# A change to a kernel

A Trainium2 kernel in raw Bass. Each change is traced through the code before it is run; then its result is given, and at the end why.

## The inputs

From the reference program:

~~~python
kernel_name = 'mk_adj_resnorm_d1_adj_r2_4fba0b'
_drawn_inputs = setup_inputs
def setup_inputs(seed: int=0):
    np.random.seed(seed)
    _w = jnp.asarray
    def _rec_inputs():
        import jax
        import jax.numpy as jnp
        _gk = jax.random.key(seed)
        x = -0.001547 + 1.001 * jax.random.normal(jax.random.fold_in(_gk, 1), (2048, 64), jnp.float32)
        _w = (1.0 + jnp.arange(2048, dtype=jnp.float32)) ** (-0.5)
        _w = _w / _w.mean()
        _pij = jnp.clip(0.000976562 * _w[:, None] * _w[None, :], 0.0, 1.0)
        _a = jax.random.uniform(jax.random.fold_in(_gk, 2), (2048, 2048)) < _pij
        _a = jnp.logical_or(_a, jnp.eye(2048, dtype=bool))
        _af = _a.astype(jnp.float32)
        _af = _af * jax.random.uniform(jax.random.fold_in(_gk, 3), (2048, 2048), jnp.float32, 0.05, 1)
        adj = _af
        return (x, adj)
    x, adj = _rec_inputs()
    def _L0_gnn_setup():
        import jax, jax.numpy as jnp
        import numpy as np
        def _laplacian(A):
            d = jnp.sum(A, axis=-1)
            dinv = 1.0 / jnp.sqrt(d)
            return A * dinv[:, None] * dinv[None, :]
        def _poly(A, theta):
            t = jax.nn.sigmoid(theta)
            N = A.shape[-1]
            P = jnp.eye(N, dtype=A.dtype)
            seg = P
            for i in range(theta.shape[0]):
                seg = seg @ A
                P = P + seg * t[i]
            return P
        key = jax.random.key(seed)
        k1, k2, k3, k4 = jax.random.split(key, 4)
        N, DIN, DOUT, K_CHEB = (2048, 64, 64, 2)
        return {'x': jax.random.normal(k1, (N, DIN), dtype=jnp.float32), 'A': jax.random.uniform(k2, (N, N), dtype=jnp.float32), 'theta': jax.random.normal(k3, (K_CHEB,), dtype=jnp.float32), 'W': jax.random.normal(k4, (DOUT, DIN), dtype=jnp.float32) / np.float32(np.sqrt(DIN)), 'b': jnp.zeros((DOUT,), dtype=jnp.float32), 'k': 4}
    _L0_gnn_all = _L0_gnn_setup()
    _L0_gnn_in = {k: v for k, v in _L0_gnn_all.items() if k in ('theta', 'W', 'b')}
    del _L0_gnn_all
    return {'x': x, 'adj': adj, 'L0_gnn_theta': _L0_gnn_in['theta'], 'L0_gnn_W': _L0_gnn_in['W'], 'L0_gnn_b': _L0_gnn_in['b']}
def setup_inputs(seed=0):
    import zlib
    import numpy as np
    out = dict(_drawn_inputs(seed))
    spreads = {'L0_gnn_b': (0.0, 0.1)}
    factors = {'L0_gnn_theta': 64.0}
    for name, (base, spread) in spreads.items():
        noise = np.random.default_rng([zlib.crc32(name.encode()), seed]).standard_normal(out[name].shape)
        drawn = base * np.exp(spread * noise) if base else spread * noise
        out[name] = jnp.asarray(drawn.astype(out[name].dtype))
    for name, factor in factors.items():
        out[name] = (out[name] * factor).astype(out[name].dtype)
    return out
~~~

## The kernel

This version passes the check below. Parts that the changes do not touch are left out, as marked.

~~~python
import concourse.bass as bass
from concourse import mybir
from contextlib import ExitStack
def adjacency_resnorm(nc, x, adj, theta, W, b, out):
    fp32 = mybir.dt.float32
    fp16 = mybir.dt.float16
    bf16 = mybir.dt.bfloat16
    u32 = mybir.dt.uint32
    ALU = mybir.AluOpType
    ACT = mybir.ActivationFunctionType
    AX = mybir.AxisListType
    P = 128
    N = adj.shape[0]
    D = x.shape[1]
    T = N // P
    BANK = 512
    NB = N // BANK
    TOPK = 4
    EPS = 1e-5
    LISTS = 2
# ... lines 21 to 46 stand in the diff
        ident = sb("ident", [P, P])
        t0_ident = sb("t0_ident", [P, P])
        ones = sb("ones", [P, P])
        my_slot = sb("my_slot", [P, 2 * T])
        tile_base = sb("tile_base", [P, 2 * T])
        tile_row = sb("tile_row", [P, 2 * T])
# ... lines 53 to 56 left out
        prefix = sb("prefix", [P, 2, P + LOOK], fp16)
# ... lines 58 to 62 left out
        looked = sb("looked", [P, 2 * T, LOOK])
        local = sb("local", [P, 2 * T])
        signs = sb("signs", [P, 2 * T])
        node = sb("node", [P, 2 * T])
        node_at = sb("node_at", [P, 2 * T])
        lists = sb("lists", [P, T, 2, LISTS], u32)
        list_now = [sb(f"list_now{s}", [P, 2, LISTS], u32) for s in range(2)]
# ... lines 70 to 79 left out
        r2 = sb("r2", [P, T])
        d2 = sb("d2", [P, T])
        c = sb("c", [P, T])
        dc = sb("dc", [P, T])
        hs = sb("hs", [P, T, D])
# ... lines 85 to 92 stand in the diff
        idx = [sb(f"idx{s}", [P, 8], u32) for s in range(PICKS)]
        coef = [sb(f"coef{s}", [P, 8]) for s in range(PICKS)]
        picked = [sb(f"picked{s}", [P, TOPK, D]) for s in range(PICKS)]
        mean = sb("mean", [P, T])
# ... lines 97 to 108 stand in the diff
        pick_block = big[1][:, 0:2 * SLOTS].bitcast(fp16).rearrange("p (h r s) -> p h r s", h=2, r=2)
        sq = big[0][:, 0:T * D].rearrange("p (t f) -> p t f", t=T)
        ps = [ctx.enter_context(nc.psum_tensor(f"ps{s}", [P, N], fp32)) for s in range(2)]
        small_in = sem("small_in")
        consts = sem("consts")
        making = sem("making")
        t01_ready = sem("t01_ready")
        d2_ready = sem("d2_ready")
        x_turned = sem("x_turned")
        x_turned_out = sem("x_turned_out")
        xw_made = sem("xw_made")
# ... lines 120 to 136 stand in the diff
        mask_turned = sem("mask_turned")
        prefix_ready = sem("prefix_ready")
        start_made = sem("start_made")
        over_ready = sem("over_ready")
        over_made = sem("over_made")
        flag_ready = sem("flag_ready")
        blocks_ready = sem("blocks_ready")
        looked_made = sem("looked_made")
# ... lines 145 to 154 stand in the diff
        all_in = [sem(f"all_in{s}") for s in range(2)]
        all_scaled = sem("all_scaled")
        all_ready = sem("all_ready")
        own_scaled = sem("own_scaled")
        own_ready = sem("own_ready")
        b_made = sem("b_made")
        b_out = sem("b_out")
        pass1 = sem("pass1")
        pass2 = sem("pass2")
        g_scaled = sem("g_scaled")
        g_ready = sem("g_ready")
        top_ready = sem("top_ready")
        idx_ready = sem("idx_ready")
# ... lines 168 to 177 left out
        def tile_of(buffer3, t):
            return buffer3[:, bass.ds(t, 1), :].rearrange("p o f -> p (o f)")
        def overflow_flag(engine):
            engine.wait_ge(flag_ready, 1)
            return engine.value_load(flag[0:1, 0:1])
        block = ctx.enter_context(nc.Block())
# ... lines 184 to 223 stand in the diff
                        own_rows(s, 2 * i + s)
            with sp.Else():
                sp.wait_ge(lists_ready, 1)
                sp.wait_ge(counted, 2 * T)
# ... lines 228 to 233 stand in the diff
                with sp.Fori(1, T // 2) as i:
                    for s in range(2):
                        sp.wait_ge(b_made, 2 * i + s - 1)
                        all_rows(s, 2 * i + s)
            sp.wait_ge(finished, 1)
            sp.dma_start(out.rearrange("(p t) f -> p t f", t=T), hs[:, :, :]).then_inc(out_stored, 16)
            sp.wait_ge(out_stored, 16)
        @block.scalar
        def _(act):
            act.dma_start(hs[:, :, :], x.rearrange("(p t) f -> p t f", t=T)).then_inc(small_in, 16)
            act.dma_start(Ws[:, :], W).then_inc(small_in, 16)
            act.dma_start(t01[:, :], theta.rearrange("(o k) -> o k", o=1).to_broadcast([P, 2])).then_inc(small_in, 16)
# ... lines 246 to 288 stand in the diff
                edges(1, 1, 3)
                root_d2()
                with act.Fori(1, T // 2 - 1) as i:
                    for s in range(2):
                        take_b(s, 2 * i + s)
                        edges(s, i + 1, 2 * i + s + 2)
# ... lines 295 to 300 stand in the diff
                with act.Fori(1, T // 2) as i:
                    for s in range(2):
                        take_b(s, 2 * i + s)
            act.wait_ge(ln_var, 1)
            nc.scalar.activation(std[:, :], var[:, :], ACT.Sqrt).then_inc(ln_root, 1)
        @block.tensor
        def _(pe):
            pe.wait_ge(consts, 1)
            pe.wait_ge(small_in, 64)
# ... lines 310 to 345 stand in the diff
            pe.wait_ge(flag_ready, 1)
            for t in range(T):
# ... lines 348 to 354 stand in the diff
            for h in range(2):
# ... lines 356 to 362 stand in the diff
                    for q in range(LISTS):
                        at = (t * LISTS + q) * P
# ... lines 365 to 380 stand in the diff
                        if k:
                            mm = nc.tensor.matmul(ps[s][:, cols], edge[s][:, k - 1, :], rows[s][k - 1][:, cols],
                                                  start=False, stop=(k == LISTS), skip_group_check=True)
                        else:
                            mm = nc.tensor.matmul(ps[s][:, cols], own[s][:, :],
                                                  A[:, bass.ds(t, 1), cols].rearrange("p o k -> p (o k)"),
                                                  start=True, stop=False, skip_group_check=True)
# ... lines 388 to 396 stand in the diff
                    for m in range(NB):
                        cols = slice(m * BANK, (m + 1) * BANK)
                        mm = nc.tensor.matmul(ps[s][:, cols], all_edges[s][:, j, :], A[:, j, cols],
                                              start=(j == 0), stop=(j == T - 1), skip_group_check=True)
# ... lines 401 to 412 stand in the diff
                    for s in range(2):
                        product_of_all(s, 2 * i + s)
        @block.vector
        def _(dve):
            chain = [0]
            def done(ins):
                chain[0] += 1
                ins.then_inc(step, 1)
                dve.wait_ge(step, chain[0])
            dve.wait_ge(x_turned, 1)
            nc.vector.tensor_copy(xT[:, :, :], ps[0][0:D, :].rearrange("f (t p) -> f t p", t=T))
            nc.vector.tensor_copy(WT[:, :], ps[1][0:D, 0:D]).then_inc(x_turned_out, 1)
# ... lines 425 to 443 stand in the diff
                done(nc.vector.tensor_tensor(tmp2[:, :], tmp2[:, :], src[:, :], ALU.mult))
                done(nc.vector.tensor_scalar(tmp2[:, :], tmp2[:, :], -0.5, 1.5, ALU.mult, ALU.add))
                done(nc.vector.tensor_tensor(dst[:, :], tmp[:, :], tmp2[:, :], ALU.mult))
# ... lines 447 to 453 stand in the diff
            nc.vector.tensor_tensor(y2[:, :], y[:, :], y[:, :], ALU.mult).then_inc(col_ready, 1)
            dve.wait_ge(mask_turned, 1)
            for h in range(2):
                done(nc.vector.tensor_tensor_scan(out=prefix[:, h, 0:P], data0=ones[:, :], data1=ps[1][:, BANK + h * P:BANK + (h + 1) * P],
                                                  initial=0.0, op0=ALU.mult, op1=ALU.add))
            nc.vector.tensor_copy(count[:, :], prefix[:, :, P - 1]).then_inc(prefix_ready, 1)
            dve.wait_ge(t01_ready, 1)
            nc.vector.tensor_scalar(w[:, :], y2[:, :], t01[:, 1:2], None, ALU.mult).then_inc(w_ready, 1)
            dve.wait_ge(start_made, 1)
            done(nc.vector.tensor_copy(start[:, :], ps[1][:, 2 * BANK:2 * BANK + 2]))
            done(nc.vector.tensor_tensor(end[:, :], start[:, :], count[:, :], ALU.add))
            nc.vector.tensor_scalar(over[:, :], end[:, :], float(SLOTS), None, ALU.is_gt).then_inc(over_ready, 1)
            for h in range(2):
# ... lines 467 to 469 left out
                done(nc.vector.tensor_scalar(past[:, h, :], slot_no, end[:, h:h + 1], None, ALU.is_ge))
                done(nc.vector.scalar_tensor_tensor(out=inside[:, h, :], in0=slot_no, scalar=start[:, h:h + 1],
                                                    in1=past[:, h, :], op0=ALU.is_ge, op1=ALU.subtract))
                for r in range(2):
                    last = nc.vector.tensor_scalar(pick_block[:, h, r, :], inside[:, h, :], parity[:, r:r + 1], None, ALU.mult)
            last.then_inc(blocks_ready, 1)
            dve.wait_ge(over_made, 1)
# ... lines 477 to 506 stand in the diff
                    nc.vector.tensor_scalar(tmp[:, :], r1[:, :], t01[:, 0:1], None, ALU.mult).then_inc(col_ready, 1)
            dve.wait_ge(col_ready, 2)
            done(nc.vector.scalar_tensor_tensor(out=tmp2[:, :], in0=r2[:, :], scalar=t01[:, 1:2], in1=tmp[:, :], op0=ALU.mult, op1=ALU.add))
            done(nc.vector.tensor_tensor(tmp[:, :], tmp2[:, :], y[:, :], ALU.mult))
            done(nc.vector.tensor_scalar(d2[:, :], tmp[:, :], 1.0, None, ALU.add))
# ... lines 512 to 514 left out
            inverse_root(c, d2)
            done(nc.vector.tensor_tensor(c[:, :], c[:, :], y[:, :], ALU.mult))
            nc.vector.tensor_tensor(dc[:, :], c[:, :], d[:, :], ALU.mult).then_inc(col_ready, 1)
            dve.wait_ge(vec_spread[2], 16)
# ... lines 519 to 534 stand in the diff
                if g_tile is not None:
                    dve.wait_ge(g_ready, g_tile + 1)
                nc.vector.tensor_tensor(picked[r][:, :, :], picked[r][:, :, :], coef[r][:, 0:TOPK, None].to_broadcast([P, TOPK, D]),
                                        ALU.mult).then_inc(weighted, 1)
                dve.wait_ge(weighted, t + 1)
                nc.vector.tensor_tensor(picked[r][:, 0:2, :], picked[r][:, 0:2, :], picked[r][:, 2:4, :], ALU.add).then_inc(pairs, 1)
                dve.wait_ge(pairs, t + 1)
                nc.vector.tensor_tensor(picked[r][:, 0, :], picked[r][:, 0, :], picked[r][:, 1, :], ALU.add).then_inc(summed, 1)
                dve.wait_ge(summed, t + 1)
                nc.vector.tensor_tensor(tile_of(hs, t), tile_of(hs, t), picked[r][:, 0, :], ALU.add).then_inc(hs_ready, 1)
            for t in range(2):
                scale(t, t)
                dve.wait_ge(g_ready, t + 1)
                find(t, t, t)
            with dve.Fori(0, (T - 4) // PICKS) as i:
                for j in range(PICKS):
                    scale(j % 2, 4 * i + j + 2)
                    add_picked(j, i, 4 * i + j, 4 * i + j + 2)
                    find(j % 2, (j + 2) % PICKS, 4 * i + j + 2)
            for t in range(T - 2, T):
                scale(t % 2, t)
# ... lines 556 to 560 left out
            done(nc.vector.tensor_reduce(mean[:, :], hs[:, :, :], AX.X, ALU.add))
            done(nc.vector.tensor_scalar(mean[:, :], mean[:, :], 1.0 / D, None, ALU.mult))
            done(nc.vector.tensor_tensor(hs[:, :, :], hs[:, :, :], mean[:, :, None].to_broadcast([P, T, D]), ALU.subtract))
            done(nc.vector.tensor_tensor(sq, hs[:, :, :], hs[:, :, :], ALU.mult))
            done(nc.vector.tensor_reduce(var[:, :], sq, AX.X, ALU.add))
            nc.vector.tensor_scalar(var[:, :], var[:, :], 1.0 / D, EPS, ALU.mult, ALU.add).then_inc(ln_var, 1)
            dve.wait_ge(ln_root, 1)
            done(nc.vector.reciprocal(rstd[:, :], std[:, :]))
            nc.vector.tensor_tensor(hs[:, :, :], hs[:, :, :], rstd[:, :, None].to_broadcast([P, T, D]), ALU.mult).then_inc(finished, 1)
        @block.gpsimd
        def _(pool):
            made = [0]
            def const(ins):
                made[0] += 1
                ins.then_inc(making, 1)
                pool.wait_ge(making, made[0])
            def keep(buffer, pattern, base, per_partition, compare=ALU.is_ge):
                const(nc.gpsimd.affine_select(out=buffer, in_=buffer, compare_op=compare, fill=0.0, base=base,
                                              pattern=pattern, channel_multiplier=per_partition))
            const(nc.gpsimd.memset(ones[:, :], 1.0))
            nc.gpsimd.affine_select(out=ident[:, :], in_=ones[:, :], compare_op=ALU.is_equal, fill=0.0, base=0,
                                    pattern=[[-1, P]], channel_multiplier=1).then_inc(consts, 1)
            const(nc.gpsimd.memset(not_own, 1.0))
            keep(not_own, [[1, T], [-1, T]], 0, 0, ALU.not_equal)
            const(nc.gpsimd.memset(before, 1.0))
            keep(before, [[1, P]], -1, -1)
            keep(before, [[-T, HALF], [0, T]], 0, 1)
            const(nc.gpsimd.memset(par4[:, :, :], 1.0))
            keep(par4[:, :, :], [[-T, 2], [-2 * T, 4]], 0, 1)
            keep(par4[:, :, :], [[T, 2], [2 * T, 4]], T - 1, -1)
            const(nc.gpsimd.tensor_tensor(par4[:, :, 0:2], par4[:, :, 0:2], par4[:, :, 2:4], ALU.add))
            const(nc.gpsimd.tensor_tensor(parity[:, :], par4[:, :, 0], par4[:, :, 1], ALU.add))
            exact = dict(allow_small_or_imprecise_dtypes=True)
# ... lines 594 to 616 stand in the diff
            def gather(s, t):
                if not (isinstance(t, int) and t < 2):
                    pool.wait_ge(b_made, t - 1)
# ... lines 620 to 633 stand in the diff
                pool.wait_ge(own_scaled, t + 1)
                nc.gpsimd.tensor_tensor(own[s][:, :], own_raw[s][:, :], t0_ident[:, :], ALU.add).then_inc(own_ready, 1)
            def pick(r, t):
                if not (isinstance(t, int) and t < PICKS):
                    pool.wait_ge(hs_ready, t - PICKS + 1)
                pool.wait_ge(xw_stored, 16)
                pool.wait_ge(idx_ready, t + 1)
                pool.nop(nofuse=True)
                for m in range(TOPK):
                    pool.indirect_dma_start(out=picked[r][:, m, :], out_offset=None, in_=xw_dram,
                                            in_offset=bass.IndirectOffsetOnAxis(ap=idx[r][:, m:m + 1], axis=0)).then_inc(picks_in[r], 16)
            def weigh_all(s, n, t):
                pool.wait_ge(all_in[s], 16 * n + 16)
                nc.gpsimd.tensor_tensor(all_edges[s], all_edges[s], w[:, :, None].to_broadcast([P, T, P]), ALU.mult).then_inc(all_scaled, 1)
                pool.wait_ge(all_scaled, t + 1)
                nc.gpsimd.tensor_tensor(tile_of(all_edges[s], t), tile_of(all_edges[s], t), t0_ident[:, :], ALU.add).then_inc(all_ready, 1)
            overflow = overflow_flag(pool)
            with pool.If(overflow == 0):
# ... lines 652 to 656 left out
                with pool.Fori(1, T // PICKS - 1) as i:
# ... lines 658 to 662 left out
            with pool.Else():
# ... lines 664 to 667 left out
                with pool.Fori(1, T // PICKS - 1) as i:
# ... lines 669 to 676 left out
def kernel(**inputs):
# ... lines 678 to 683 left out
    for name in _INS:
        a = _np.ascontiguousarray(inputs[name])
        arrays[f"in_{name}_dram"] = a
        args.append(nc.dram_tensor(f"in_{name}_dram", a.shape, _mybir.dt.from_np(a.dtype), kind="ExternalInput").ap())
    out = nc.dram_tensor("out_0_dram", inputs["x"].shape, _mybir.dt.float32, kind="ExternalOutput").ap()
# ... lines 689 to 691 left out
~~~

## The check

Each version is built for the chip and then run in the instruction-level simulator with its race detector on. The run must end, and the outputs must be finite and agree with the reference within bounds. A version can fail by a data race, a semaphore race, a deadlock, NaN or inf, wrong values, a read of memory that it has not written, or a refusal by the build. The simulator fills memory that was never written with NaN and refuses most reads of bytes that still belong to an earlier tile.

## Change 1, to the kernel above

~~~diff
--- before.py
+++ after.py
@@ -21,26 +21,27 @@
     SLOTS = LISTS * P
     HALF = T // 2
     LOOK = 3
-    AT_RING = 4
+    STAGES = 4
     PICKS = 4
     AHEAD = 4
-    DIAG = 384
+    LOOKED_AT = 384
+    SUMS_AT = 3 * BANK
+    EARLY = 2
     with ExitStack() as ctx:
         def sb(name, shape, dt=fp32):
             return ctx.enter_context(nc.sbuf_tensor(name, shape, dt))
         def sem(name):
             return ctx.enter_context(nc.semaphore(name))
-        at_dram = nc.dram_tensor("at_dram", [T * N + 1, P], fp32, kind="Internal").ap()
+        at_dram = nc.dram_tensor("at_dram", [T * N + 1, P + 1], fp32, kind="Internal").ap()
         at_tiles = at_dram[0:T * N, :].rearrange("(t p j) i -> t p j i", t=T, j=T)
         xw_dram = nc.dram_tensor("xw_dram", [N, D], fp32, kind="Internal").ap()
-        w_dram = nc.dram_tensor("w_dram", [N, 1], fp32, kind="Internal").ap()
         vec_dram = [nc.dram_tensor(f"vec_dram{n}", [P, T], fp32, kind="Internal").ap() for n in range(3)]
         A = sb("A", [P, T, N])
-        big = [sb(f"big{n}", [P, N]) for n in range(6)]
-        stage = big[0:2]
-        at_stage = [big[2 + n][:, :].rearrange("p (j i) -> p j i", j=T) for n in range(AT_RING)]
+        big = [sb(f"big{n}", [P, N]) for n in range(STAGES)]
+        stage = big
         rows = [big[0:2], big[2:4]]
-        G = big[4:6]
+        at = [sb(f"at{s}", [P, T, P + 1]) for s in range(2)]
+        G = [at[s][:, :, :].rearrange("p j i -> p (j i)")[:, 0:N] for s in range(2)]
         all_edges = [big[2 * s][:, :].rearrange("p (j i) -> p j i", j=T) for s in range(2)]
         vec = sb("vec", [P, N])
         junk = sb("junk", [P, N], bf16)
@@ -85,8 +86,7 @@
         Ws = sb("Ws", [D, D])
         WT = sb("WT", [D, D])
         b_all = sb("b_all", [P, D])
-        edge = [sb(f"edge{s}", [P, LISTS, P]) for s in range(2)]
-        edge_w = [sb(f"edge_w{s}", [P, LISTS]) for s in range(2)]
+        edge = [sb(f"edge{s}", [P, LISTS, P + 1]) for s in range(2)]
         own_raw = [sb(f"own_raw{s}", [P, P]) for s in range(2)]
         own = [sb(f"own{s}", [P, P]) for s in range(2)]
         top = [sb(f"top{s}", [P, 8]) for s in range(PICKS)]
@@ -97,12 +97,12 @@
         var = sb("var", [P, T])
         std = sb("std", [P, T])
         rstd = sb("rstd", [P, T])
-        xT = big[5][0:D, :].rearrange("f (t p) -> f t p", t=T)
+        xT = G[1][0:D, :].rearrange("f (t p) -> f t p", t=T)
         xw = vec[:, 0:T * D].rearrange("p (t f) -> p t f", t=T)
         not_own = picked[0][:, :, :].rearrange("p m f -> p (m f)").rearrange("p (t j) -> p t j", t=T)
         before = picked[1][:, 0:2, :].rearrange("p m f -> p (m f)")
         slot_no = picked[2][:, :, :].rearrange("p m f -> p (m f)")
-        zero_row = own[0][0:1, :]
+        zero_row = picked[3][:, :, :].rearrange("p m f -> p (m f)")[0:1, 0:P + 1]
         mask = big[0][:, 0:T * T].rearrange("p (t j) -> p t j", t=T)
         past = big[0][:, BANK:BANK + 2 * SLOTS].rearrange("p (h s) -> p h s", h=2)
         inside = big[0][:, 2 * BANK:2 * BANK + 2 * SLOTS].rearrange("p (h s) -> p h s", h=2)
@@ -120,17 +120,17 @@
         xw_out = sem("xw_out")
         xw_stored = sem("xw_stored")
         zero_stored = sem("zero_stored")
-        loaded = [sem(f"loaded{s}") for s in range(2)]
+        loaded = [sem(f"loaded{s}") for s in range(STAGES)]
         resident = sem("resident")
         turned = sem("turned")
         turned_out = sem("turned_out")
         col_summed = sem("col_summed")
-        at_stored = [sem(f"at_stored{s}") for s in range(AT_RING)]
+        w_placed = sem("w_placed")
+        at_stored = [sem(f"at_stored{s}") for s in range(2)]
         rooted = sem("rooted")
         step = sem("step")
         col_ready = sem("col_ready")
         w_ready = sem("w_ready")
-        w_stored = sem("w_stored")
         vec_stored = [sem(f"vec_stored{n}") for n in range(3)]
         vec_spread = [sem(f"vec_spread{n}") for n in range(3)]
         mask_ready = sem("mask_ready")
@@ -145,10 +145,10 @@
         prefix_made = sem("prefix_made")
         local_ready = sem("local_ready")
         counted = sem("counted")
+        listing = sem("listing")
         lists_ready = sem("lists_ready")
         list_taken = sem("list_taken")
         edges_in = [sem(f"edges_in{s}") for s in range(2)]
-        edge_w_in = [sem(f"edge_w_in{s}") for s in range(2)]
         rows_in = [[sem(f"rows_in{s}{q}") for q in range(LISTS)] for s in range(2)]
         own_in = [sem(f"own_in{s}") for s in range(2)]
         edges_ready = sem("edges_ready")
@@ -184,40 +184,41 @@
         @block.sync
         def _(sp):
             adj_tiles = adj.rearrange("(p t) k -> t p k", t=T)
-            for s in range(2):
+            for s in range(STAGES):
                 sp.dma_start(stage[s][:, :], adj_tiles[s]).then_inc(loaded[s], 16)
-            with sp.Fori(1, T // 2) as i:
-                for s in range(2):
-                    sp.wait_ge(resident, 2 * i + s - 1)
-                    sp.wait_ge(col_summed, 2 * i + s - 1)
-                    sp.dma_start(stage[s][:, :], adj_tiles[bass.ds(2 * i + s, 1)].rearrange("o p k -> p (o k)")).then_inc(loaded[s], 16)
+            with sp.Fori(1, T // STAGES) as i:
+                for s in range(STAGES):
+                    sp.wait_ge(resident, STAGES * (i - 1) + s + 1)
+                    sp.wait_ge(col_summed, STAGES * (i - 1) + s + 1)
+                    sp.dma_start(stage[s][:, :], adj_tiles[bass.ds(STAGES * i + s, 1)].rearrange("o p k -> p (o k)")).then_inc(loaded[s], 16)
             sp.wait_ge(col_ready, 1)
             sp.wait_ge(xw_stored, 16)
             sp.dma_start(vec_dram[0], y[:, :]).then_inc(vec_stored[0], 16)
             sp.wait_ge(vec_stored[0], 16)
             sp.dma_start(vec[:, :], vec_dram[0].rearrange("p t -> (p t)").rearrange("(o k) -> o k", o=1).to_broadcast([P, N])).then_inc(vec_spread[0], 16)
-            sp.wait_ge(w_ready, 1)
-            sp.dma_start(w_dram.rearrange("(p t) o -> p (t o)", t=T), w[:, :]).then_inc(w_stored, 16)
-            for s in range(AT_RING):
-                sp.wait_ge(at_stored[s], 16 * (T // AT_RING))
             def spread(n, vector):
                 sp.wait_ge(col_ready, n + 1)
                 sp.dma_start(vec_dram[n], vector[:, :]).then_inc(vec_stored[n], 16)
                 sp.wait_ge(vec_stored[n], 16)
                 sp.dma_start(vec[:, :], vec_dram[n].rearrange("p t -> (p t)").rearrange("(o k) -> o k", o=1).to_broadcast([P, N])).then_inc(vec_spread[n], 16)
             def own_rows(s, t):
-                sp.dma_start(own_raw[s][:, :], at_tiles[bass.ds(t, 1), :, bass.ds(t, 1), :].rearrange("a p b i -> p (a b i)")).then_inc(own_in[s], 16)
+                sp.dma_start(own_raw[s][:, :], at_tiles[bass.ds(t, 1), :, bass.ds(t, 1), 0:P].rearrange("a p b i -> p (a b i)")).then_inc(own_in[s], 16)
             def all_rows(s, t):
-                sp.dma_start(all_edges[s], at_tiles[bass.ds(t, 1)].rearrange("o p j i -> p (o j) i")).then_inc(all_in[s], 16)
+                sp.dma_start(all_edges[s], at_tiles[bass.ds(t, 1), :, :, 0:P].rearrange("o p j i -> p (o j) i")).then_inc(all_in[s], 16)
             overflow = overflow_flag(sp)
             with sp.If(overflow == 0):
                 for s in range(2):
+                    sp.wait_ge(at_stored[s], 16)
                     own_rows(s, s)
                 for s in range(2):
                     sp.wait_ge(own_ready, s + 1)
+                    sp.wait_ge(at_stored[s], 16 * 2)
                     own_rows(s, s + 2)
-                spread(1, v)
+                    if s == 0:
+                        spread(1, v)
                 spread(2, c)
+                for s in range(2):
+                    sp.wait_ge(at_stored[s], 16 * HALF)
                 with sp.Fori(2, T // 2) as i:
                     for s in range(2):
                         sp.wait_ge(own_ready, 2 * i + s - 1)
@@ -228,6 +229,7 @@
                 sp.wait_ge(resident, T)
                 sp.wait_ge(col_summed, T)
                 for s in range(2):
+                    sp.wait_ge(at_stored[s], 16 * HALF)
                     all_rows(s, s)
                 spread(1, v)
                 spread(2, c)
@@ -246,43 +248,68 @@
             act.dma_start(b_all[:, :], b.rearrange("(o k) -> o k", o=1).to_broadcast([P, D])).then_inc(small_in, 16)
             act.wait_ge(small_in, 64)
             nc.scalar.activation(t01[:, :], t01[:, :], ACT.Sigmoid).then_inc(t01_ready, 1)
-            with act.Fori(0, T // 2) as i:
-                for s in range(2):
+            with act.Fori(0, T // STAGES) as i:
+                for s in range(STAGES):
                     act.wait_ge(loaded[s], 16 * i + 16)
-                    nc.scalar.activation(tile_of(A, 2 * i + s), stage[s][:, :], ACT.Copy,
-                                         accum_out=d[:, bass.ds(2 * i + s, 1)]).then_inc(resident, 1)
+                    nc.scalar.activation(tile_of(A, STAGES * i + s), stage[s][:, :], ACT.Copy,
+                                         accum_out=d[:, bass.ds(STAGES * i + s, 1)]).then_inc(resident, 1)
             act.wait_ge(resident, T)
             nc.scalar.activation(root[:, :], d[:, :], ACT.Sqrt).then_inc(rooted, 1)
+            def take_turned(t):
+                s = t % 2
+                room = ps[0] if t < EARLY else ps[1]
+                for h in range(2):
+                    act.wait_ge(turned, 2 * t + h + 1)
+                    if h == 0 and t >= 2:
+                        act.wait_ge(at_stored[s], 16 * (t // 2))
+                    nc.scalar.activation(at[s][:, h * HALF:(h + 1) * HALF, 0:P],
+                                         room[:, h * 2 * BANK:(h + 1) * 2 * BANK].rearrange("p (j i) -> p j i", j=HALF),
+                                         ACT.Copy).then_inc(turned_out, 1)
+                if t < 2:
+                    act.wait_ge(w_ready, 1)
+                    nc.scalar.activation(at[s][:, :, P], w[:, :], ACT.Copy).then_inc(w_placed, 1)
+                    act.wait_ge(w_placed, t + 1)
+                act.wait_ge(turned_out, 2 * t + 2)
+                act.dma_start(at_tiles[t], at[s][:, :, :]).then_inc(at_stored[s], 16)
+            for t in range(EARLY):
+                take_turned(t)
             act.wait_ge(local_ready, 1)
             for h in range(2):
                 act.wait_ge(prefix_made, h + 1)
-                with act.Fori(0, T) as n:
-                    nc.scalar.activation(junk[:, bass.ds(n * P, P)], ps[0][:, bass.ds(n * P, P)], ACT.Sign, scale=-1.0,
-                                         bias=local[:, bass.ds(n + h * T, 1)],
-                                         accum_out=signs[:, bass.ds(n + h * T, 1)]).then_inc(counted, 1)
+                for n in range(T):
+                    nc.scalar.activation(junk[:, n * P:(n + 1) * P], ps[0][:, n * P:(n + 1) * P], ACT.Sign, scale=-1.0,
+                                         bias=local[:, n + h * T:n + h * T + 1],
+                                         accum_out=signs[:, n + h * T:n + h * T + 1]).then_inc(counted, 1)
                 if h == 0:
+                    take_turned(2)
                     act.wait_ge(counted, T)
+            take_turned(3)
             def edges(s, n, t):
                 act.wait_ge(own_in[s], 16 * n + 16)
                 nc.scalar.activation(own_raw[s][:, :], own_raw[s][:, :], ACT.Copy,
                                      scale=w[:, bass.ds(t, 1)]).then_inc(own_scaled, 1)
                 act.wait_ge(edges_in[s], 32 * n + 32)
-                act.wait_ge(edge_w_in[s], 32 * n + 32)
                 for q in range(LISTS):
-                    last = nc.scalar.activation(edge[s][:, q, :], edge[s][:, q, :], ACT.Copy, scale=edge_w[s][:, q:q + 1])
+                    last = nc.scalar.activation(edge[s][:, q, 0:P], edge[s][:, q, 0:P], ACT.Copy, scale=edge[s][:, q, P:P + 1])
                 last.then_inc(edges_ready, 1)
             def take_b(s, t):
                 act.wait_ge(b_made, t + 1)
-                if not (isinstance(t, int) and t < 2):
+                if isinstance(t, int) and t < 2:
+                    act.wait_ge(at_stored[s], 16 * HALF)
+                else:
                     act.wait_ge(idx_ready, t - 1)
-                nc.scalar.activation(G[s][:, :], ps[s][:, :], ACT.Copy).then_inc(b_out, 1)
+                nc.scalar.activation(G[s], ps[s][:, :], ACT.Copy).then_inc(b_out, 1)
             def root_d2():
                 act.wait_ge(d2_ready, 1)
                 nc.scalar.activation(root[:, :], d2[:, :], ACT.Sqrt).then_inc(rooted, 1)
             overflow = overflow_flag(act)
             with act.If(overflow == 0):
-                edges(0, 0, 0)
-                edges(1, 0, 1)
+                for t in range(4, T):
+                    take_turned(t)
+                    if t == 6:
+                        edges(0, 0, 0)
+                    if t == 10:
+                        edges(1, 0, 1)
                 take_b(0, 0)
                 edges(0, 1, 2)
                 take_b(1, 1)
@@ -295,6 +322,8 @@
                 take_b(0, T - 2)
                 take_b(1, T - 1)
             with act.Else():
+                for t in range(4, T):
+                    take_turned(t)
                 take_b(0, 0)
                 take_b(1, 1)
                 root_d2()
@@ -310,36 +339,42 @@
             for t in range(T):
                 nc.tensor.transpose(ps[0][0:D, t * P:(t + 1) * P], hs[:, t, :], ident[:, :])
             nc.tensor.transpose(ps[1][0:D, 0:D], Ws[:, :], ident[0:D, 0:D]).then_inc(x_turned, 1)
+            def column_sums(s, i):
+                pe.wait_ge(loaded[s], 16 * i + 16)
+                for j in range(T):
+                    mm = nc.tensor.matmul(ps[1][:, bass.ds(SUMS_AT + (STAGES * i + s) * T + j, 1)], stage[s][:, j:N:T], ones[:, 0:1],
+                                          start=True, stop=True, skip_group_check=True)
+                mm.then_inc(col_summed, 1)
+            column_sums(0, 0)
+            column_sums(1, 0)
             pe.wait_ge(x_turned_out, 1)
             for t in range(T):
                 mm = nc.tensor.matmul(ps[1][:, t * D:(t + 1) * D], xT[:, t, :], WT[:, :], start=True, stop=True)
             mm.then_inc(xw_made, 1)
+            column_sums(2, 0)
+            column_sums(3, 0)
+            with pe.Fori(1, T // STAGES) as i:
+                for s in range(STAGES):
+                    column_sums(s, i)
+            def turn(t):
+                pe.wait_ge(resident, T)
+                room = ps[0] if t < EARLY else ps[1]
+                for h in range(2):
+                    if t not in (0, EARLY):
+                        pe.wait_ge(turned_out, 2 * t + h - 1)
+                    for j in range(h * HALF, (h + 1) * HALF):
+                        mm = nc.tensor.transpose(room[:, j * P:(j + 1) * P], A[:, t, j:N:T], ident[:, :])
+                    mm.then_inc(turned, 1)
             pe.wait_ge(xw_out, 1)
-            def turn(s, i):
-                pe.wait_ge(loaded[s], 16 * i + 16)
-                for h in range(2):
-                    if not (isinstance(i, int) and 2 * s + h < 2):
-                        pe.wait_ge(turned_out, 4 * i + max(0, 2 * s + h - 1))
-                    half = ps[0][:, h * 2 * BANK:(h + 1) * 2 * BANK]
-                    for j in range(HALF):
-                        mm = nc.tensor.transpose(half[:, j * P:(j + 1) * P], stage[s][:, h * HALF + j:N:T], ident[:, :])
-                    mm.then_inc(turned, 1)
-                for j in range(T):
-                    mm = nc.tensor.matmul(ps[1][:, bass.ds((2 * i + s) * T + j, 1)], stage[s][:, j:N:T], ones[:, 0:1],
-                                          start=True, stop=True, skip_group_check=True)
-                mm.then_inc(col_summed, 1)
-            turn(0, 0)
-            turn(1, 0)
-            with pe.Fori(1, T // 2) as i:
-                for s in range(2):
-                    turn(s, i)
             pe.wait_ge(mask_ready, 1)
             for h in range(2):
                 mm = nc.tensor.transpose(ps[1][:, BANK + h * P:BANK + (h + 1) * P],
                                          mask[:, h * HALF:(h + 1) * HALF, :].rearrange("p t j -> p (t j)"), ident[:, :])
             mm.then_inc(mask_turned, 1)
+            turn(0)
             pe.wait_ge(prefix_ready, 1)
             nc.tensor.matmul(ps[1][:, 2 * BANK:2 * BANK + 2], before, count[:, :], start=True, stop=True).then_inc(start_made, 1)
+            turn(1)
             pe.wait_ge(over_ready, 1)
             nc.tensor.matmul(ps[1][:, 2 * BANK + 8:2 * BANK + 10], ones[:, :], over[:, :], start=True, stop=True).then_inc(over_made, 1)
             pe.wait_ge(blocks_ready, 1)
@@ -348,7 +383,7 @@
                 h, g, r = t // HALF, (t % HALF) // 2, t % 2
                 k = slice(32 * g, 32 * g + 32)
                 for q in range(LISTS):
-                    at = g * BANK + DIAG + ((h * 2 + r) * LISTS + q) * LOOK
+                    at = g * BANK + LOOKED_AT + ((h * 2 + r) * LISTS + q) * LOOK
                     mm = nc.tensor.matmul(ps[1][:, at:at + LOOK], pick_block[k, h, r, q * P:(q + 1) * P],
                                           prefix[k, h, P:P + LOOK], start=True, stop=True, skip_group_check=True)
             mm.then_inc(looked_made, 1)
@@ -356,7 +391,7 @@
                 if h == 1:
                     pe.wait_ge(counted, T)
                 else:
-                    pe.wait_ge(turned_out, 2 * T)
+                    pe.wait_ge(turned_out, 2 * EARLY)
                 for t in range(HALF):
                     g, r = t // 2, t % 2
                     k = slice(32 * g, 32 * g + 32)
@@ -365,16 +400,23 @@
                         mm = nc.tensor.matmul(ps[0][:, at:at + P], pick_block[k, h, r, q * P:(q + 1) * P],
                                               prefix[k, h, 0:P], start=True, stop=True, skip_group_check=True)
                 mm.then_inc(prefix_made, 1)
-            def product(s, n, t):
+                if h == 0:
+                    pe.wait_ge(local_ready, 1)
+                    turn(2)
+            turn(3)
+            def product(s, n, t, between=()):
                 pe.wait_ge(own_ready, t + 1)
                 pe.wait_ge(edges_ready, t + 1)
-                if isinstance(t, int):
+                if isinstance(t, int) and t == 0:
                     pe.wait_ge(counted, 2 * T)
-                    pe.wait_ge(local_ready, 1)
+                elif isinstance(t, int) and t == 1:
+                    pe.wait_ge(turned_out, 2 * T)
                 else:
                     pe.wait_ge(b_out, t - 1)
                 for k in range(LISTS + 1):
                     if k:
+                        for other in between[k - 1:k]:
+                            turn(other)
                         pe.wait_ge(rows_in[s][k - 1], 16 * n + 16)
                     for m in range(NB):
                         cols = slice(m * BANK, (m + 1) * BANK)
@@ -388,9 +430,10 @@
                 mm.then_inc(b_made, 1)
             def product_of_all(s, t):
                 pe.wait_ge(all_ready, t + 1)
-                if isinstance(t, int):
+                if isinstance(t, int) and t == 0:
                     pe.wait_ge(counted, 2 * T)
-                    pe.wait_ge(local_ready, 1)
+                elif isinstance(t, int) and t == 1:
+                    pe.wait_ge(turned_out, 2 * T)
                 else:
                     pe.wait_ge(b_out, t - 1)
                 for j in range(T):
@@ -401,12 +444,18 @@
                 mm.then_inc(b_made, 1)
             overflow = overflow_flag(pe)
             with pe.If(overflow == 0):
-                product(0, 0, 0)
+                for t in range(4, 8):
+                    turn(t)
+                product(0, 0, 0, between=(8, 9))
+                for t in range(10, T):
+                    turn(t)
                 product(1, 0, 1)
                 with pe.Fori(1, T // 2) as i:
                     for s in range(2):
                         product(s, i, 2 * i + s)
             with pe.Else():
+                for t in range(4, T):
+                    turn(t)
                 product_of_all(0, 0)
                 product_of_all(1, 1)
                 with pe.Fori(1, T // 2) as i:
@@ -425,19 +474,6 @@
             nc.vector.tensor_tensor(hs[:, :, :], hs[:, :, :], b_all[:, None, :].to_broadcast([P, T, D]), ALU.add)
             dve.wait_ge(xw_made, 1)
             nc.vector.tensor_copy(xw, ps[1][:, 0:T * D].rearrange("p (t f) -> p t f", t=T)).then_inc(xw_out, 1)
-            def take_turned(s, i):
-                for h in range(2):
-                    dve.wait_ge(turned, 2 * AT_RING * i + 2 * s + h + 1)
-                    if h == 0 and not isinstance(i, int):
-                        dve.wait_ge(at_stored[s], 16 * i)
-                    nc.vector.tensor_copy(at_stage[s][:, h * HALF:(h + 1) * HALF, :],
-                                          ps[0][:, h * 2 * BANK:(h + 1) * 2 * BANK].rearrange("p (j i) -> p j i", j=HALF)
-                                          ).then_inc(turned_out, 1)
-            for s in range(AT_RING):
-                take_turned(s, 0)
-            with dve.Fori(1, T // AT_RING) as i:
-                for s in range(AT_RING):
-                    take_turned(s, i)
             def inverse_root(dst, src):
                 done(nc.vector.reciprocal(tmp[:, :], root[:, :]))
                 done(nc.vector.tensor_tensor(tmp2[:, :], tmp[:, :], tmp[:, :], ALU.mult))
@@ -447,7 +483,7 @@
             dve.wait_ge(col_summed, T)
             dve.wait_ge(consts, 2)
             dve.wait_ge(resident, T)
-            nc.vector.scalar_tensor_tensor(out=mask, in0=ps[1][:, 0:T * T].rearrange("p (t j) -> p t j", t=T), scalar=0.0,
+            nc.vector.scalar_tensor_tensor(out=mask, in0=ps[1][:, SUMS_AT:SUMS_AT + T * T].rearrange("p (t j) -> p t j", t=T), scalar=0.0,
                                            in1=not_own, op0=ALU.not_equal, op1=ALU.mult).then_inc(mask_ready, 1)
             dve.wait_ge(rooted, 1)
             inverse_root(y, d)
@@ -477,30 +513,22 @@
             done(nc.vector.tensor_reduce(over_sum[:, :], ps[1][:, 2 * BANK + 8:2 * BANK + 10], AX.X, ALU.add))
             nc.vector.tensor_copy(flag[:, :], over_sum[:, :]).then_inc(flag_ready, 1)
             dve.wait_ge(looked_made, 1)
-            banks = ps[1][:, :].rearrange("p (g n) -> p g n", g=NB)[:, :, DIAG:DIAG + 4 * LISTS * LOOK]
+            banks = ps[1][:, :].rearrange("p (g n) -> p g n", g=NB)[:, :, LOOKED_AT:LOOKED_AT + 4 * LISTS * LOOK]
             looked_v = looked[:, :, :].rearrange("p (h g rq) l -> p h g rq l", h=2, g=NB)
             for h in range(2):
                 last = nc.vector.tensor_copy(looked_v[:, h], banks.rearrange("p g (h rq l) -> p h g rq l", h=2, l=LOOK)[:, h])
             done(last)
             done(nc.vector.tensor_tensor(local[:, :], my_slot[:, :], looked[:, :, 0], ALU.subtract))
             nc.vector.tensor_scalar(local[:, :], local[:, :], 0.5, None, ALU.add).then_inc(local_ready, 1)
-            dve.wait_ge(counted, 2 * T)
-            done(nc.vector.tensor_scalar(node[:, :], signs[:, :], T / 2.0, T * P / 2.0, ALU.mult, ALU.add))
-            done(nc.vector.tensor_tensor(node[:, :], node[:, :], looked[:, :, 1], ALU.add))
-            done(nc.vector.tensor_tensor(node[:, :], node[:, :], tile_base[:, :], ALU.subtract))
-            done(nc.vector.tensor_tensor(node_at[:, :], node[:, :], tile_row[:, :], ALU.add))
-            done(nc.vector.tensor_scalar(node_at[:, :], node_at[:, :], float(-T * N), None, ALU.add))
-            done(nc.vector.tensor_tensor(node_at[:, :], node_at[:, :], looked[:, :, 2], ALU.mult))
-            done(nc.vector.tensor_scalar(node_at[:, :], node_at[:, :], float(T * N), None, ALU.add))
-            done(nc.vector.tensor_tensor(node[:, :], node[:, :], looked[:, :, 2], ALU.mult))
-            nc.vector.tensor_copy(lists[:, :, 0, :], node[:, :].rearrange("p (t q) -> p t q", t=T))
-            nc.vector.tensor_copy(lists[:, :, 1, :], node_at[:, :].rearrange("p (t q) -> p t q", t=T)).then_inc(lists_ready, 1)
             for n, (result, passed) in enumerate(((r1, pass1), (r2, pass2))):
                 dve.wait_ge(vec_spread[n], 16)
-                with dve.Fori(0, T) as t:
-                    nc.vector.scalar_tensor_tensor(out=junk[:, :], in0=tile_of(A, t), scalar=1.0, in1=vec[:, :],
-                                                   op0=ALU.mult, op1=ALU.mult, accum_out=result[:, bass.ds(t, 1)]).then_inc(passed, 1)
-                    dve.wait_ge(passed, t + 1)
+                if n == 0:
+                    dve.wait_ge(counted, 2 * T)
+                with dve.Fori(0, T // 8) as i:
+                    for j in range(8):
+                        nc.vector.scalar_tensor_tensor(out=junk[:, :], in0=tile_of(A, 8 * i + j), scalar=1.0, in1=vec[:, :],
+                                                       op0=ALU.mult, op1=ALU.mult, accum_out=result[:, bass.ds(8 * i + j, 1)]).then_inc(passed, 1)
+                        dve.wait_ge(passed, 8 * i + j + 1)
                 if n == 0:
                     dve.wait_ge(pass1, T)
                     done(nc.vector.tensor_tensor(v[:, :], y2[:, :], r1[:, :], ALU.mult))
@@ -519,16 +547,16 @@
             dve.wait_ge(col_ready, 3)
             def scale(s, t):
                 dve.wait_ge(b_out, t + 1)
-                nc.vector.tensor_tensor(G[s][:, :], G[s][:, :], vec[:, :], ALU.mult).then_inc(g_scaled, 1)
+                nc.vector.tensor_tensor(G[s], G[s], vec[:, :], ALU.mult).then_inc(g_scaled, 1)
                 dve.wait_ge(g_scaled, t + 1)
-                diagonal = G[s][:, :].rearrange("p (k o) -> p k o", o=T)[:, :, bass.ds(t, 1)].rearrange("p k o -> p (k o)")
+                diagonal = G[s].rearrange("p (k o) -> p k o", o=T)[:, :, bass.ds(t, 1)].rearrange("p k o -> p (k o)")
                 nc.vector.scalar_tensor_tensor(out=diagonal, in0=ident[:, :], scalar=dc[:, bass.ds(t, 1)], in1=diagonal,
                                                op0=ALU.mult, op1=ALU.add).then_inc(g_ready, 1)
             def find(s, r, t):
-                nc.vector.max(out=top[r][:, :], in_=G[s][:, :]).then_inc(top_ready, 1)
+                nc.vector.max(out=top[r][:, :], in_=G[s]).then_inc(top_ready, 1)
                 dve.wait_ge(top_ready, t + 1)
                 nc.vector.tensor_scalar(coef[r][:, :], top[r][:, :], c[:, bass.ds(t, 1)], None, ALU.mult).then_inc(coef_ready, 1)
-                nc.vector.max_index(out=idx[r][:, :], in_max=top[r][:, :], in_values=G[s][:, :]).then_inc(idx_ready, 1)
+                nc.vector.max_index(out=idx[r][:, :], in_max=top[r][:, :], in_values=G[s]).then_inc(idx_ready, 1)
             def add_picked(r, n, t, g_tile=None):
                 dve.wait_ge(picks_in[r], 16 * TOPK * (n + 1))
                 dve.wait_ge(coef_ready, t + 1)
@@ -594,23 +622,31 @@
             const(nc.gpsimd.iota(slot_no, [[1, SLOTS]], base=0, channel_multiplier=0, **exact))
             const(nc.gpsimd.iota(my_slot[:, :], [[0, T], [P, LISTS]], base=0, channel_multiplier=1, **exact))
             const(nc.gpsimd.iota(tile_base[:, :], [[0, 2], [T, HALF], [0, LISTS]], base=0, channel_multiplier=0, **exact))
-            const(nc.gpsimd.iota(tile_row[:, :], [[N, T], [0, LISTS]], base=0, channel_multiplier=0, **exact))
+            const(nc.gpsimd.iota(tile_row[:, :], [[N, T], [0, LISTS]], base=-T * N, channel_multiplier=0, **exact))
             const(nc.gpsimd.memset(zero_row, 0.0))
             nc.gpsimd.iota(part_no[:, :], [[0, 1]], base=0, channel_multiplier=1, **exact).then_inc(consts, 1)
             pool.dma_start(at_dram[T * N:T * N + 1, :], zero_row).then_inc(zero_stored, 16)
             pool.wait_ge(xw_out, 1)
             pool.dma_start(xw_dram.rearrange("(p t) f -> p t f", t=T), xw).then_inc(xw_stored, 16)
-            with pool.Fori(0, T // AT_RING) as i:
-                for s in range(AT_RING):
-                    pool.wait_ge(turned_out, 2 * AT_RING * i + 2 * s + 2)
-                    pool.dma_start(at_tiles[bass.ds(AT_RING * i + s, 1)].rearrange("o p j i -> p (o j) i"),
-                                   at_stage[s]).then_inc(at_stored[s], 16)
             pool.wait_ge(t01_ready, 1)
             nc.gpsimd.tensor_tensor(t0_ident[:, :], ident[:, :], t01[:, 0:1].to_broadcast([P, P]), ALU.mult).then_inc(making, 1)
             pool.wait_ge(making, made[0] + 1)
-            for s in range(AT_RING):
-                pool.wait_ge(at_stored[s], 16 * (T // AT_RING))
-            pool.wait_ge(w_stored, 16)
+            steps = [0]
+            def done(ins):
+                steps[0] += 1
+                ins.then_inc(listing, 1)
+                pool.wait_ge(listing, steps[0])
+            pool.wait_ge(local_ready, 1)
+            done(nc.gpsimd.tensor_tensor(looked[:, :, 1], looked[:, :, 1], tile_base[:, :], ALU.subtract))
+            pool.wait_ge(counted, 2 * T)
+            done(nc.gpsimd.tensor_scalar(node[:, :], signs[:, :], T / 2.0, T * P / 2.0, ALU.mult, ALU.add))
+            done(nc.gpsimd.tensor_tensor(node[:, :], node[:, :], looked[:, :, 1], ALU.add))
+            done(nc.gpsimd.tensor_tensor(node_at[:, :], node[:, :], tile_row[:, :], ALU.add))
+            done(nc.gpsimd.tensor_tensor(node_at[:, :], node_at[:, :], looked[:, :, 2], ALU.mult))
+            done(nc.gpsimd.tensor_scalar(node_at[:, :], node_at[:, :], 1.0, float(T * N), ALU.mult, ALU.add))
+            done(nc.gpsimd.tensor_tensor(node[:, :], node[:, :], looked[:, :, 2], ALU.mult))
+            nc.gpsimd.tensor_copy(lists[:, :, 0, :], node[:, :].rearrange("p (t q) -> p t q", t=T))
+            nc.gpsimd.tensor_copy(lists[:, :, 1, :], node_at[:, :].rearrange("p (t q) -> p t q", t=T)).then_inc(lists_ready, 1)
             pool.wait_ge(resident, T)
             pool.wait_ge(col_summed, T)
             pool.wait_ge(lists_ready, 1)
@@ -620,14 +656,12 @@
                 nc.gpsimd.tensor_copy(list_now[s][:, :, :].rearrange("p a q -> p (a q)"),
                                       lists[:, bass.ds(t, 1), :, :].rearrange("p o a q -> p (o a q)")).then_inc(list_taken, 1)
                 pool.wait_ge(zero_stored, 16)
+                pool.wait_ge(at_stored[s], 16 * (t // 2 + 1) if isinstance(t, int) else 16 * HALF)
                 pool.wait_ge(list_taken, t + 1)
                 pool.nop(nofuse=True)
                 for q in range(LISTS):
                     pool.indirect_dma_start(out=edge[s][:, q, :], out_offset=None, in_=at_dram,
                                             in_offset=bass.IndirectOffsetOnAxis(ap=list_now[s][:, 1, q:q + 1], axis=0)).then_inc(edges_in[s], 16)
-                for q in range(LISTS):
-                    pool.indirect_dma_start(out=edge_w[s][:, q:q + 1], out_offset=None, in_=w_dram,
-                                            in_offset=bass.IndirectOffsetOnAxis(ap=list_now[s][:, 0, q:q + 1], axis=0)).then_inc(edge_w_in[s], 16)
                 for q in range(LISTS):
                     pool.indirect_dma_start(out=rows[s][q][:, :], out_offset=None, in_=adj,
                                             in_offset=bass.IndirectOffsetOnAxis(ap=list_now[s][:, 0, q:q + 1], axis=0)).then_inc(rows_in[s][q], 16)
~~~

### Trace

1. The diff, hunk by hunk.
 - Constants and buffers: at_dram rows widen to 129 words. `big` goes from 6 buffers to 4, and all 4 are stages. New `at[0..1]` is [128,16,129]; `G` is the first 2048 words of each. w_dram goes.
 - `edge` becomes `[P, LISTS, P + 1]`; edge_w goes.
 - xT moves to G[1] and zero_row to picked[3].
 - Semaphores: `loaded` has 4, `at_stored` 2; `w_placed` and `listing` are new; w_stored and edge_w_in go.
 - SP: a 4-deep load loop, own_rows gated on at_stored, spread(1, v) moved inside the loop.
 - ACT: 4-deep residency, take_turned (from DVE), the tile stores, counting unrolled, edges scaled from column P, take_b gated on at_stored.
 - PE: column sums into ps[1] bank 3, turns from A in ps[0] and then ps[1], `between` turns inside product.
 - DVE: take_turned and the list arithmetic go; both passes are unrolled by 8.
 - Pool: stores go, list arithmetic arrives, gather is gated on at_stored, the weight gathers go.

2. Space. `big` loses 2 × 8192 = 16384 bytes a partition and `at` adds 2 × 16 × 129 × 4 = 16512. `edge` grows by 16 and edge_w gives back 16. Net growth is 128 bytes, and several allocations are left out, so no total is formed.

3. Load ring. For tile 4i+s, SP waits `resident` and `col_summed` at `STAGES * (i - 1) + s + 1`. At i=1, s=0 that is 1; at i=3, s=3 it is 12, tile 11, the previous user of stage 3. PE sums tiles 0, 1, then 2, 3, then the loop, so col_summed counts in tile order. Both readers wait `loaded[s]` at 16i+16, and the refill comes only after both have read. Closed.

4. Does bank 3 of ps[1] collide with DVE? Sums go to columns 1536 to 1791. DVE meanwhile reads ps[0] and ps[1] columns 0 to 1023 (xT, WT, xw), which are other banks. The mask reads bank 3 after `dve.wait_ge(col_summed, T)`. Looked columns 384 to 407 of a bank lie above the sums' 256. Each sum is its own start=True group, and the Trainium skill's PSUM page says such a start clears bits, not data. Closed.

5. Turns 0 to 3. turn(0) writes ps[0] with no turned_out wait; ps[0] was last read for xT, before x_turned_out. turn(1) waits 1, then 2. The prefix matmuls wait `turned_out` ≥ 4. turn(2) takes ps[1] after `pe.wait_ge(local_ready, 1)`, by which time DVE has read the looked columns. turn(3) waits 5 and 6, met by take_turned(2), which ACT runs before the second count. ACT's wait for w_ready depends on mask_turned and the prefix scan, neither behind turn(1). No cycle.

6. Reuse of at[s]. take_turned(2) waits at_stored[0] ≥ 16, take_turned(14) waits 112. The store waits `turned_out, 2 * t + 2`, and `w_placed` for the first two tiles. Column P is not touched by the copies to `0:P`, so w stays. Row t·N + kT + j holds w[k, j], the weight of that node. take_b(0,0) overwrites at[0] only after at_stored[0] ≥ 128. Closed.

7. Later turns against ACT. turn(7) waits up to 14, met by take_turned(6), which precedes edges(0,0,0). Product 0 then needs own_ready 1 and edges_ready 1, both fed by that edges call and by SP and Pool, with no later turn needed. Inside it turn(8) waits 15 and 16, met by take_turned(7), and turn(9) waits 17 and 18. turn(11) waits 22, met by take_turned(10), before edges(1,0,1). Product 1 waits 32. Pool's calling lines are left out, so its exact order is not checked. The turns write ps[1] while product 0 accumulates in ps[0], so no bank is shared.

8. Pool list arithmetic. All operands are SBUF, as the engine needs, since the skill allows GpSimd no PSUM. `looked[:, :, 1]` is altered after local_ready. signs are read after counted 32. tile_row now starts at −32768, so (node + row − TN)·valid + TN is unchanged. Each step waits on `listing`. The last two copies precede lists_ready, and the gather waits on it. Closed.

9. zero_row in picked[3] is stored to at_dram early. In the taken branch gather waits `zero_stored` before Pool can fill picked[3]. In the overflow branch the relevant lines are left out.

10. Every user of `edge` must agree with the new width of 129.
 - Indirect gather: `out=edge[s][:, q, :]` writes 129 words from a 129-word row of at_dram. It agrees.
 - ACT: `edge[s][:, q, 0:P]` with `scale=edge[s][:, q, P:P + 1]`. It agrees.
 - PE in product, in lines that no hunk touches: `nc.tensor.matmul(ps[s][:, cols], edge[s][:, k - 1, :], rows[s][k - 1][:, cols],`.

 Is the stationary operand still 128 wide there? Before, edge was [128, 2, 128], so `edge[s][:, k - 1, :]` was [128, 128]. Now it is [128, 129]. The matmul computes lhsT.T @ rhs, so the result would be [129, 512], while `ps[s][:, cols]` is [128, 512].

11. Could a hunk cover that line? The hunk starting at new line 400 ends at `cols = slice(m * BANK, (m + 1) * BANK)`, and the next starts at `mm.then_inc(b_made, 1)`. The matmul between them stands as printed, with a bare `:`. It is emitted for k = 1 and 2 in product 0, product 1 and the loop. The If is a runtime branch, so these are built whatever the flag holds. The skill's tensor engine page gives the stationary operand as 128×128, and memory has 128 partitions, so a 129-column weight with a 128-partition output is not a legal instruction.

12. Other users of widened views: own_rows and all_rows slice `0:P`. own[s] keeps 128 columns. all_edges sits on big with 128 columns, and G is 2048 wide. Only the edge matmul misses its slice.

13. Weighing. The waits, ring counts and bank assignments traced above close. The gathers from at_dram while ACT stores later tiles are ordered tile by tile by at_stored; they would matter only at run time. The 129-wide stationary operand is certain on every schedule and is met while instructions are being built, before simulation. The forecast is a refusal by the build at the matmul on `edge[s][:, k - 1, :]`.

Verdict before the run: the build refuses it (chance of passing: 3 in 100).

### Result

The version was refused by the build.

~~~text
AssertionError: matmul output partition dimension mismatch: expected 129 (lhsT free dimension), but got 128
  line 723, in kernel: adjacency_resnorm(nc, *args, out)
  line 335, in adjacency_resnorm: @block.tensor
  line 449, in _: product(0, 0, 0, between=(8, 9))
  line 424, in product: mm = nc.tensor.matmul(ps[s][:, cols], edge[s][:, k - 1, :], rows[s][k - 1][:, cols],
~~~

## Trying a fix

Steps 10 and 11 found this fault. The message's 129 is the free size of `edge[s][:, k - 1, :]` after `edge` became `[P, LISTS, P + 1]`, and its 128 is the partitions of `ps[s][:, cols]`. The stationary operand needs the slice `0:P`, leaving column P to ACT's scale.

~~~diff
--- before.py
+++ after.py
@@ -422,5 +422,5 @@
                         cols = slice(m * BANK, (m + 1) * BANK)
                         if k:
-                            mm = nc.tensor.matmul(ps[s][:, cols], edge[s][:, k - 1, :], rows[s][k - 1][:, cols],
+                            mm = nc.tensor.matmul(ps[s][:, cols], edge[s][:, k - 1, 0:P], rows[s][k - 1][:, cols],
                                                   start=False, stop=(k == LISTS), skip_group_check=True)
                         else:
~~~

The slice `0:P` gives a [128, 128] weight, the one that ACT scales, so the product is again [128, 512]. The other printed users of `edge` already fit 129 words. The refusal may have hidden a second fault: the race detector has not yet judged the reordered turns, the Pool list arithmetic, or the gathers that run beside later tile stores, and the left-out Pool lines are unchecked. These leave a real but smaller risk. Chance of passing: 70 in 100.

The patched version passed the check.

The run confirms that slicing the stationary operand to `0:P` removes the refusal, and that the race detector, the waits and the values hold for the inputs drawn; it was not run on a chip. The patch cures the fault: column P stays in `edge` for ACT's scale. It gives up no part of the change, and the printed code shows no other place to mend. The run does not show which side of the `overflow` branch it took.

## Why change 1 failed

The rule that decides the case is `lhsT.T @ rhs`, from the Trainium skill's tensor engine page: the free size of the stationary operand is the output's partition count, and that operand is 128×128. Before the change `edge` ended in `P`, so the bare colon in this untouched line meant exactly the columns that the product needs.

On a chip. The build refuses this version, so no program exists and nothing reaches a chip.

The trace in hindsight. Steps 10 and 11 decided it and hold. Steps 7 and 9 rested partly on left-out Pool lines.

Step 13 left the gathers to run time. Each gather names all of `at_dram`, while its wait `16 * (t // 2 + 1)` for the unrolled tiles covers the stores of that tile's `at_stored[s]` only as far as tile t, so later stores may still be in flight. The patched version passed with the race detector on, so the check raised no objection to that order or to the rest of the new schedule.

To carry over. When a buffer's last dimension is widened to carry an extra column, check every bare `:` on that dimension in lines the diff does not touch, matmul stationary operands first, since their width fixes the output's partition count.
